# A change to a kernel

A Trainium2 kernel in raw Bass. Each change is traced through the code before it is run; then its result is given, and at the end why.

## The inputs

The reference program's inputs, by name, type and shape:

~~~text
x: float32 [32, 128, 256]
ctx_1024: float32 [32, 128, 256]
g_xattn: float32 [1]
g_ffn: float32 [1]
L0_xattn_Wi: float32 [256, 256]
L0_xattn_bi: float32 [256]
L0_xattn_Wg: float32 [256, 256]
L0_xattn_bg: float32 [256]
L0_xattn_A: float32 [256, 256]
L0_xattn_Bm: float32 [256, 256]
L0_xattn_Wo: float32 [256, 256]
L0_xattn_bo: float32 [256]
L0_xattn_decay: float32 [1, 16, 1]
L0_ffn_w_shared_in: float32 [256, 512]
L0_ffn_w_shared_out: float32 [256, 256]
L0_ffn_w1_shared: float32 [256, 512]
L0_ffn_w2: float32 [8, 256, 256]
L0_ffn_w_gate: float32 [256, 8]
L0_ffn_gate_bias: float32 [8]
~~~

## The kernel

This version passes the check below. Parts that the changes do not touch are left out, as marked.

~~~python
from contextlib import ExitStack
import concourse.bass as bass
from concourse import mybir
F32 = mybir.dt.float32
F32R = mybir.dt.float32r
F16 = mybir.dt.float16
U32 = mybir.dt.uint32
I32 = mybir.dt.int32
ALU = mybir.AluOpType
ACT = mybir.ActivationFunctionType
AX_X = mybir.AxisListType.X
P = 128
B, S, D = 32, 128, 256
KC = D // P
BLOCKS = P // 32
HEADS = 16
E = 8
STEPS = 8
HALVES = 2
J = STEPS // HALVES
TOK = STEPS * B
TILES = S // STEPS
EPS = 1e-5
WARMUP = 6
PSCALE = 256.0
XSCALE = 1024.0
HEADROOM = 32768.0
TINY = 1e-30
WO, SO, SH, W1, WGATE, W2 = range(6)
POW2 = 0x7F800000
ROUND = 8388608.0
CHUNKS = ((0, 4), (4, 4), (8, 4))
DENSE = 12
IDS = 8
def chunk_of(t):
    return next(q for q, (first, n) in enumerate(CHUNKS) if first <= t < first + n)
def last_of(q):
    return CHUNKS[q][0] + CHUNKS[q][1] - 1
def blocks_of(q):
    return 4 * CHUNKS[q][1] + E - 1
def words_of(q):
    return -(-blocks_of(q) // IDS)
def duos_of(q):
    return (blocks_of(q) + 1) // 2
def duos_before(q):
    return sum(duos_of(n) for n in range(q))
MOST_BLOCKS = max(blocks_of(q) for q in range(len(CHUNKS)))
MOST_WORDS = -(-MOST_BLOCKS // IDS)
RING = 4
PIECES = [0, 8, 16, MOST_BLOCKS]
IN_RING = [[sum(1 for n in range(duos_before(q + 1)) if n % RING == r) for r in range(RING)] for q in range(len(CHUNKS))]
def gated_layer(nc, x, ctx_in, g_xattn, g_ffn, Wi, bi, Wg, bg, A, Bm, Wo, bo, decay,
                w_shared_in, w_shared_out, w1_shared, w2, w_gate, gate_bias, out):
    with ExitStack() as stack:
        def sb(name, shape, dt=F32):
            return stack.enter_context(nc.sbuf_tensor(name, shape, dt))
        def two(name, shape, dt=F32):
            return [sb(f"{name}{n}", shape, dt) for n in range(2)]
        def one(name, shape, dt=F32):
            return [sb(name, shape, dt)] * 2
        def sem(name):
            return stack.enter_context(nc.semaphore(name))
# ... lines 63 to 136 left out
        hs_s = (sb("hs_hi", [P, KC, TOK], F16), sb("hs_lo", [P, KC, TOK], F16))
        hid_s = [(sb(f"hid_hi{n}", [P, KC, TOK], F16), sb(f"hid_lo{n}", [P, KC, TOK], F16)) for n in range(2)]
        hid_rows = [sb(f"hid_rows{n}", [P, HALVES, 2, D], F16) for n in range(6)]
        acc = [raw_sq[n] for n in ("Wi", "Wg", "Bm", "A")] + [WgT, BmT, raw_sq["Wo"], raw_sq["so"]] + raw_w2
        hid_t = [raw_wide[n][:, k, :].bitcast(F16).rearrange("p (k r) -> p k r", k=2 * KC) for n in ("sh", "w1") for k in range(KC)]
        y_sb = [squares[n][:, k, :] for n in ("sh", "w1") for k in range(KC)]
        yg = [sb(f"yg{n}", [P, HALVES, 2, D]) for n in range(4)]
        zeros = sb("zeros", [P, 2 * D], F16)
        ones16 = sb("ones16", [P, P], F16)
        upper = sb("upper", [P, P], F16)
        ones8 = sb("ones8", [P, E])
        block_at = sb("block_at", [1, MOST_WORDS * IDS])
        hots = [sb(f"hots{q}", [P, 2 * n, 2, E], F16) for q, (_, n) in enumerate(CHUNKS)]
# ... lines 150 to 154 left out
        near, rounded, needed, upto, before = (sb(n, [P, E]) for n in ("near", "rounded", "needed", "upto", "before"))
# ... lines 156 to 160 left out
        mix = sb("mix", [P, TILES, HALVES, 2])
        hrows = [nc.dram_tensor(f"hrows{n}", [MOST_BLOCKS * P, 2 * D], F16).ap() for n in range(2)]
        yrows = [nc.dram_tensor(f"yrows{n}", [MOST_BLOCKS * P, D], F32).ap() for n in range(2)]
# ... lines 164 to 193 left out
        rec = [stack.enter_context(nc.psum_tensor(f"rec{n}", [P, KC, TOK], F32)) for n in range(2)]
        bank = [stack.enter_context(nc.psum_tensor(f"bank{n}", [P, 512], F32)) for n in range(6)]
# ... lines 196 to 216 left out
        gt_ready, inp_ready, cn_ready = sem("gt_ready"), sem("inp_ready"), sem("cn_ready")
# ... lines 218 to 236 left out
        zeroed = [sem("zeroed0"), sem("zeroed1")]
        prefix_done, routing, routed = sem("prefix_done"), sem("routing"), sem("routed")
        scattered = sem("scattered")
        ht_in = [sem(f"ht_in{r}") for r in range(RING)]
        duo_done, y_ready = sem("duo_done"), sem("y_ready")
        y_out = [sem(f"y_out{r}") for r in range(RING)]
        gathered = [sem(f"gathered{r}") for r in range(4)]
        first_added, combined, mix_ready = sem("first_added"), sem("combined"), sem("mix_ready")
        top_ready, ld_ready, lt_ready = sem("top_ready"), sem("ld_ready"), sem("lt_ready")
        numden, rden_ready, ex_ready, esum_ready, rsum_ready, rsg_ready = (
            sem(n) for n in ("numden_ready", "rden_ready", "ex_ready", "esum_ready", "rsum_ready", "rsg_ready"))
        top_at_ready, chosen_ready, hot_ready, hot_w_ready, picked_ready, wts_ready = (
            sem(n) for n in ("top_at_ready", "chosen_ready", "hot_ready", "hot_w_ready", "picked_ready", "wts_ready"))
# ... lines 250 to 252 left out
        pair_used = [sem(f"pair_used{k}") for k in range(E)]
        BIASES = 16 * 2
        SMALL = 16 * 4
        B_WO, B_SO, B_INP, B_GATE, B_T2, B_LG, B_COUNT = 4, 0, 2, 3, 0, 3, 1
        B_SHA, B_SHB, B_W1A, B_W1B = 0, 1, 0, 1
        B_TX = [1, 1] + [2] * (TILES - 2)
        B_PAIR = [4, 1, 2, 5, 4, 5, 5, 1]
        def flat(t3):
            return t3.rearrange("p a b -> p (a b)")
        def halves(ap):
            return ap.rearrange("p (s b j) -> p s b j", s=HALVES, b=B)
        def by_time(ap):
            return ap.rearrange("p b (j s) -> p s b j", s=HALVES)
        def step_of(t3, t):
            return t3[:, :, :].rearrange("p c (s b j) -> p c s b j", s=HALVES, b=B)[:, :, t % HALVES, :, t // HALVES]
        class Static:
            static = True
            def n(self, m):
                return m + 1
            def steps(self, m, t):
                return STEPS * m + t
            def dma(self, m):
                return 16 * (m // 2 + 1)
            def dense(self, m):
                return DENSE <= m < TILES
            def nth(self, m):
                return m - DENSE + 1
            def pairs(self, m, n):
                return E * (m - DENSE) + n + 1
            def context(self, m):
                return 16 * BLOCKS * (m // 2 + 1)
            def has(self, m):
                return 0 <= m < TILES
            def tile(self, m):
                return m
        LAST = TILES + 3
        def run(eng, iteration):
            for i in range(1, LAST):
                iteration(i, first)
        AT = ([(i, slot) for i in (8, 9, 10, 12) for slot in (0, 2, 3, 5)] + [(13, slot) for slot in (0, 1, 2, 3, 5)]
              + [(14, slot) for slot in (0, 1, 2)] + [(16, slot) for slot in range(6) for _ in range(2)])
        DUOS = {}
        for n, at in enumerate(AT):
            DUOS.setdefault(at, []).append(n)
        START = [AT[duos_before(q)][0] for q in range(len(CHUNKS))]
        COMBINE = {12: (0,), 13: (1, 2), 14: (3,), 16: (4, 5), 17: (6, 7), 18: (8, 9, 10, 11)}
        def duo_bank(n, i, slot):
            if i < TILES:
                return bank[{0: 5, 1: 3, 2: 5, 3: 4, 5: 5}[slot]][:, :]
            return flat(rec[n % 2][:, :, :])
        def duo_chunk(n):
            q = next(q for q in range(len(CHUNKS)) if n < duos_before(q + 1))
            j = n - duos_before(q)
            return q, j, min(2, blocks_of(q) - 2 * j)
        def evacuated(i, slot):
            return max(n for at, ns in DUOS.items() if at <= (i, slot) for n in ns) + 1
        first = Static()
        block = stack.enter_context(nc.Block())
        @block.sync
        def _(sp):
            def part(t2):
                return t2[:, :].rearrange("(b j) e -> b j e", j=J)
            def load_x(m, k):
                sp.dma_start(x_sb[m % 2][:, :], x_tiles[k.tile(m)]).then_inc(x_in[m % 2], 16)
            def load_xr(i, k):
                sp.dma_start(xr_sb[i % 2][:, :], x_tiles[k.tile(i)]).then_inc(xr_in[i % 2], 16)
            def load_c(m, k):
                for i in range(BLOCKS):
                    sp.dma_start(c_sb[m % 2][32 * i:32 * (i + 1), :, :], c_tiles[k.tile(m), i]).then_inc(c_in[m % 2], 16)
            def square(n, w):
                sp.dma_start(raw_sq[n][:, :, :], w.rearrange("(k p) i -> p k i", p=P)).then_inc(load[n], 16)
# ... lines 324 to 352 left out
            def turn_rows(n):
                q, j, blocks = duo_chunk(n)
                if j == 0:
                    sp.wait_ge(scattered, 16 * 4 * (last_of(q) + 1))
                if n < RING:
                    sp.wait_ge(wide_lo, 3)
                else:
                    sp.wait_ge(duo_done, n - RING + 1)
                sp.dma_start_transpose(hid_t[n % RING][:, :, 0:blocks * P],
                                       hrows[q % 2][2 * P * j:2 * P * j + blocks * P, :]).then_inc(ht_in[n % RING], 16)
            def store_y(n):
                q, j, blocks = duo_chunk(n)
                if q >= 2 and j == 0:
                    for r in range(4):
                        sp.wait_ge(gathered[r], 64 * sum(1 for t in range(last_of(q - 2) + 1) if t % 4 == r))
                sp.wait_ge(y_ready, n + 1)
                sp.dma_start(yrows[q % 2][2 * P * j:2 * P * j + blocks * P, :].rearrange("(b p) d -> p b d", p=P),
                             y_sb[n % RING].rearrange("p (b d) -> p b d", d=D)[:, 0:blocks, :]).then_inc(y_out[n % RING], 16)
            def cleared(n, piece):
                if n == 0 and piece == 0:
                    sp.wait_ge(zeros_ready, 1)
                at = slice(PIECES[piece], PIECES[piece + 1])
                sp.dma_start(hrows[n].rearrange("(b p) d -> p b d", p=P)[:, at, :],
                             zeros[:, :].unsqueeze(1).to_broadcast([P, at.stop - at.start, 2 * D])).then_inc(zeroed[n], 16)
            def store_out(t):
                sp.wait_ge(combined, t + 1)
                sp.dma_start(o_tiles[t], acc[t][:, :, :].rearrange("p s d -> p (s d)")).then_inc(out_done[t % 2], 16)
            def iteration(i, k):
                m = i + 3
                if k.has(m):
                    sp.wait_ge(xn1_ready, k.n(m - 2))
                    load_x(m, k)
                m = i + 3
                if k.has(m):
                    sp.wait_ge(turned, k.n(m - 2))
                    load_c(m, k)
                if k.has(i):
                    if k.has(i - 2):
                        sp.wait_ge(x1_ready, k.n(i - 2))
                    load_xr(i, k)
                if i <= 6:
                    cleared((i - 1) // 3, (i - 1) % 3)
                for t in COMBINE.get(i - 1, ()):
                    store_out(t)
                for slot in range(STEPS):
                    for n in DUOS.get((i, slot), ()):
                        store_y(n)
                        if n + RING < duos_before(duo_chunk(n)[0] + 1):
                            turn_rows(n + RING)
                for q in range(len(CHUNKS)):
                    if i == START[q] - 1:
                        for n in range(RING):
                            turn_rows(duos_before(q) + n)
                if k.dense(i - 3):
                    sp.wait_ge(pair_used[E - 1], k.nth(i - 3))
                    sp.dma_start(o_tiles[i - 3], acc[i - 3][:, :, :].rearrange("p s d -> p (s d)")).then_inc(out_done[(i - 3) % 2], 16)
            run(sp, iteration)
            for t in COMBINE[LAST - 1]:
                store_out(t)
            for n in range(2):
                sp.wait_ge(out_done[n], 16 * (TILES // 2))
        @block.tensor
        def _(pe):
            def transposed(dst, src):
                for kr in range(KC):
                    for kc in range(KC):
                        last = pe.transpose(dst[:, kc * D + kr * P:kc * D + (kr + 1) * P],
                                            src[:, kr, kc * P:(kc + 1) * P], ident[:, :])
                return last
            def composed(dst, right):
                for kc in range(KC):
                    for mk in range(KC):
                        last = pe.matmul(dst[:, kc * D:(kc + 1) * D], raw_sq["Wi"][:, mk, kc * P:(kc + 1) * P],
                                         right[:, mk, :], start=(kc == 0 and mk == 0), stop=(mk == KC - 1),
                                         skip_group_check=True)
                return last
            def feature_product(dst, n, acts, start, col=0, done=None):
                w_hi, w_lo = split[n]
                a_hi, a_lo = acts
# ... lines 432 to 441 left out
            def token_product(dst, w, acts, s, start):
                a_hi, a_lo = acts
                first = start
                for kc in range(KC):
                    for a, part in ((a_hi, 0), (a_hi, 1), (a_lo, 0)):
                        last = pe.matmul(dst, a[:, kc, s * P:(s + 1) * P], w(part, kc), start=first,
                                         stop=(kc == KC - 1 and a is a_lo), skip_group_check=True)
                        first = False
                return last
# ... lines 451 to 466 left out
            def pair(n, m):
                q, s = n // 2, n % 2
                last = token_product(bank[B_PAIR[n]][:, :],
                                     lambda part, kc: split["w2"][part][:, kc, 2 * q:2 * q + 2, :].rearrange("p e c -> p (e c)"),
                                     hid_s[m % 2], s, True)
                last.then_inc(pair_done[n], 1)
# ... lines 473 to 532 left out
            def inp_product(a, k):
                if not k.has(a):
                    return
                if a == 1:
                    pe.wait_ge(inp_ready, k.n(0))
                pe.wait_ge(ret_hi, k.n(a))
                pe.wait_ge(ret_lo, k.n(a))
                feature_product(bank[B_INP], "inp", ret_s[a % 2], True).then_inc(inp_done, 1)
            def gate_product(a, k):
                if not k.has(a):
                    return
                if k.has(a - 1):
                    pe.wait_ge(gt_ready, k.n(a - 1))
                if k.has(a - 3):
                    pe.wait_ge(lg_ready, k.n(a - 3))
                if (a - 1, 1) in DUOS:
                    pe.wait_ge(y_ready, evacuated(a - 1, 1))
                feature_product(bank[B_GATE], "gate", ret_s[a % 2], True).then_inc(gate_done, 1)
            def addend_bm(a, k):
                if not k.has(a):
                    return
                pe.wait_ge(bias_in, k.n(a))
                rec_flat = flat(rec[a % 2][:, :, :])
                feature_product(rec_flat, "bm", ret_s[a % 2], False).then_inc(bm_done, 1)
            def addend_a(a, k):
                if not k.has(a):
                    return
                pe.wait_ge(cn_ready, k.n(a))
                for oc in range(KC):
                    for kc in range(KC):
                        last = pe.matmul(rec[a % 2][:, oc, :], whole_a[:, kc, oc * P:(oc + 1) * P], cn[a % 2][:, kc, :],
                                         start=False, stop=(kc == KC - 1), skip_group_check=True)
                last.then_inc(ac_done, 1)
# ... lines 566 to 630 left out
            def w1_part(d, col, dst, done, k):
                if k.dense(d):
                    feature_product(dst, "w1", xn2_s[d % 2], True, col=col).then_inc(done, 1)
                    return
                for s in range(HALVES):
                    last = token_product(dst[:, s * D:(s + 1) * D], lambda part, kc: split["w1"][part][:, kc, col:col + D],
                                         xn2_s[d % 2], s, s == 0)
                last.then_inc(done, 1)
            def duos_at(i, slot):
                for n in DUOS.get((i, slot), ()):
                    if n == 0:
                        pe.wait_ge(w2_lo, E)
                    if i >= TILES:
                        pe.wait_ge(st_ready, STEPS * TILES)
                        if AT[n - 2][0] >= TILES:
                            pe.wait_ge(y_ready, n - 1)
                    elif slot == 0:
                        if (i - 1, 5) in DUOS:
                            pe.wait_ge(y_ready, evacuated(i - 1, 5))
                    elif slot == 1:
                        pe.wait_ge(lg_ready, i - 1)
                    elif slot == 2:
                        pe.wait_ge(y_ready, evacuated(i, 0))
                    elif slot == 3:
                        pe.wait_ge(x1_ready, i)
                    else:
                        pe.wait_ge(y_ready, evacuated(i, 2))
                    duo(n, duo_bank(n, i, slot))
            def iteration(i, k):
# ... lines 660 to 671 left out
                if k.dense(e):
                    pe.wait_ge(pair_used[3], k.nth(e))
                    pair(5, e)
                recurrence(i, 1, k)
# ... lines 676 to 690 left out
                if k.dense(e):
                    pe.wait_ge(pair_used[5], k.nth(e))
                    pair(6, e)
                recurrence(i, 3, k)
# ... lines 695 to 705 left out
                if k.dense(e):
                    if k.has(d):
                        pe.wait_ge(hid_ready, k.n(d))
                    pe.wait_ge(pair_used[1], k.nth(e))
                    pair(7, e)
                recurrence(i, 4, k)
# ... lines 712 to 714 left out
                if k.dense(d):
                    if k.has(c):
                        pe.wait_ge(x1_ready, k.n(c))
                    if k.dense(e):
                        pe.wait_ge(pair_used[4], k.nth(e))
                    pe.wait_ge(hid_hi, k.n(d))
                    pe.wait_ge(hid_lo, k.n(d))
# ... lines 722 to 728 left out
                if k.dense(d):
                    if k.dense(e):
                        pe.wait_ge(pair_used[7], k.nth(e))
                    pair(1, d)
                    pe.wait_ge(inp_ready, min(k.n(a), TILES))
                    if k.dense(e):
                        pe.wait_ge(pair_used[2], k.nth(e))
                    pair(2, d)
                    if (i, 2) in DUOS and i < TILES:
                        pe.wait_ge(y_ready, evacuated(i, 2))
                    if k.dense(e):
                        pe.wait_ge(pair_used[6], k.nth(e))
                    pair(3, d)
                recurrence(i, 6, k)
                x_transposed(f, k)
                addend_a(a, k)
                if k.has(c):
# ... lines 746 to 750 left out
                if k.dense(d):
                    pe.wait_ge(pair_used[0], k.nth(d))
                    pair(4, d)
                recurrence(i, 7, k)
                if k.has(c):
# ... lines 756 to 762 left out
                    if k.dense(d):
                        pe.wait_ge(pair_used[1], k.nth(d))
                    feature_product(bank[B_SHB], "sh", xn2_s[c % 2], True, col=D).then_inc(sh_done, 1)
                    if c == 0:
                        pe.wait_ge(wide_lo, 2)
                    if k.has(a):
                        pe.wait_ge(gt_ready, k.n(a))
                    else:
                        pe.wait_ge(lg_ready, k.n(d))
                    for s in range(HALVES):
                        for kc in range(KC):
                            for v in xn2_s[c % 2]:
                                last = pe.matmul(bank[B_LG][:, s * 2 * E:(s + 1) * 2 * E], v[:, kc, s * P:(s + 1) * P],
                                                 wgate_s[:, kc, :], start=(s == 0 and kc == 0 and v is xn2_s[c % 2][0]),
                                                 stop=(kc == KC - 1 and v is xn2_s[c % 2][1]), skip_group_check=True)
                    last.then_inc(lg_done, 1)
            run(pe, iteration)
        @block.scalar
        def _(act):
            def tanh_step(i, t, k):
                if k.has(i):
                    if t == 0 and k.has(i - 2):
                        act.wait_ge(wo_done, k.n(i - 2))
                    act.wait_ge(sum_done, k.steps(i, t) + 1)
                    act.activation(step_of(state[i % 2], t), step_of(rec[i % 2], t), ACT.Tanh,
                                   scale=1.0 / PSCALE).then_inc(st_ready, 1)
# ... lines 789 to 799 left out
            def bias_set(a, k):
                if not k.has(a):
                    return
                if k.static and a == 0:
                    act.wait_ge(setup_dve, 6)
                if k.static and a == 1:
                    act.wait_ge(setup_dve, 7)
                if k.has(a - 2):
                    act.wait_ge(st_ready, k.steps(a - 2, STEPS))
                act.copy(flat(rec[a % 2][:, :, :]), flat(bm_bias[:, :, :])).then_inc(bias_in, 1)
            def wo_preset(c, k):
# ... lines 811 to 817 left out
                if (c, 3) in DUOS:
                    act.wait_ge(y_ready, evacuated(c, 3))
                if k.dense(c - 2):
                    act.wait_ge(pair_used[4], k.nth(c - 2))
                act.copy(bank[B_WO][:, :].rearrange("p (s d) -> p s d", s=HALVES),
                         bo_fold[:, :].unsqueeze(1).to_broadcast([P, HALVES, D])).then_inc(wo_bias, 1)
            def ret_high(a, k):
                if not k.has(a):
                    return
                act.wait_ge(ret_ready, k.n(a))
                if k.has(a - 1):
                    act.wait_ge(bm_done, k.n(a - 1))
                act.copy(flat(ret_s[a % 2][0][:, :, :]), flat(ret[a % 2][:, :, :])).then_inc(ret_hi, 1)
            def inp_biased(a, k):
                if not k.has(a):
                    return
                act.wait_ge(inp_done, k.n(a))
                if k.has(a - 1):
                    act.wait_ge(cn_ready, k.n(a - 1))
                for kc in range(KC):
                    last = act.activation(inp[a % 2][:, kc, :], bank[B_INP][:, kc * TOK:(kc + 1) * TOK],
                                          ACT.Identity, bias=cols[:, kc:kc + 1])
                last.then_inc(inp_ready, 1)
            def gate_tanh(a, k):
                if not k.has(a):
# ... lines 843 to 870 left out
            def w2_high(e):
                act.wait_ge(load["w2"], 16 * E)
                act.wait_ge(scale_chain, 20)
                act.mul(raw_w2[e][:, :, :], raw_w2[e][:, :, :], scale[:, W2:W2 + 1]).then_inc(scaled, 1)
                act.wait_ge(scaled, e + 4)
                act.copy(split["w2"][0][:, :, e, :], raw_w2[e][:, :, :]).then_inc(ffn2_hi, 1)
# ... lines 877 to 929 left out
            tanh_step(0, 7, first)
            def y_evacuated(i, slot):
                for n in DUOS.get((i, slot), ()):
                    act.wait_ge(duo_done, n + 1)
                    if n < RING:
                        act.wait_ge(wsum_done, 3)
                    else:
                        act.wait_ge(y_out[n % RING], 16 * (n // RING))
                    cols = slice(0, duo_chunk(n)[2] * D)
                    act.copy(y_sb[n % RING][:, cols], duo_bank(n, i, slot)[:, cols]).then_inc(y_ready, 1)
            def y_evacuated_at(i, spot):
                if i < TILES:
                    slots = {2: (0, 1), 3: (2,), 5: (3,), 6: (5,)}.get(spot, ())
                else:
                    slots = (spot - 1,)
                for slot in slots:
                    y_evacuated(i, slot)
            def iteration(i, k):
                a, c, d, f = i + 1, i - 1, i - 2, i + 2
# ... lines 949 to 971 left out
                tanh_step(i, 2, k)
                y_evacuated_at(i, 2)
                bias_set(a, k)
                if i == 1:
                    act.wait_ge(scaled, 3)
                    act.copy(flat(split["w1"][0][:, :, :]), flat(raw_wide["w1"][:, :, :])).then_inc(wide_hi, 1)
                if 3 <= i <= 6:
                    w2_high(2 * (i - 3))
                tanh_step(i, 3, k)
                inp_biased(a, k)
                if k.has(d):
                    act.wait_ge(hid_ready, k.n(d))
                    if k.dense(d):
                        if k.dense(d - 2):
                            act.wait_ge(pair_done[E - 1], k.nth(d - 2))
                        act.copy(flat(hid_s[d % 2][0][:, :, :]), flat(hid[:, :, :])).then_inc(hid_hi, 1)
                    else:
# ... lines 989 to 1014 left out
                tanh_step(i, 7, k)
                if k.has(c):
                    act.wait_ge(sha_done, k.n(c))
                    if k.has(c - 1):
                        act.wait_ge(hs_ready, k.n(c - 1))
                    act.activation(flat(sil_s[:, :, :]), bank[B_SHA][:, :], ACT.Silu, scale=in_un[:, 0:1]).then_inc(sil_s_ready, 1)
                if 3 <= i <= 6:
                    w2_high(2 * (i - 3) + 1)
            run(act, iteration)
        @block.vector
        def _(dve):
            def low(n, whole, hi, signal):
                dve.tensor_tensor(n, whole, hi.bitcast(F32) if hi.dtype == F32R else hi, ALU.subtract).then_inc(signal, 1)
            def weight_max(n, w, names):
                dve.wait_ge(load[n], names)
                dve.tensor_reduce(wmax[:, w:w + 1], {"Wo": raw_sq["Wo"], "so": raw_sq["so"], "sh": raw_wide["sh"], "w1": raw_wide["w1"],
                                                     "wgate": raw_wgate}[n][:, :, :].rearrange("p k d -> p (k d)"),
                                  AX_X, ALU.max, apply_absolute_value=True).then_inc(wmax_ready, 1)
            def expert_max(e):
                dve.wait_ge(load["w2"], 16 * E)
                dve.tensor_reduce(w2max[:, e:e + 1], flat(raw_w2[e][:, :, :]), AX_X, ALU.max,
                                  apply_absolute_value=True).then_inc(wmax_ready, 1)
            def power_scales(lo, hi, n, sums):
                cols = slice(lo, hi)
                dve.tensor_scalar(wsum[:, cols], sums[:, cols], TINY, None, ALU.max).then_inc(scale_chain, 1)
                dve.wait_ge(scale_chain, n + 1)
                dve.reciprocal(wsum[:, cols], wsum[:, cols]).then_inc(scale_chain, 1)
                dve.wait_ge(scale_chain, n + 2)
                dve.tensor_scalar(scale[:, cols].bitcast(I32), wsum[:, cols].bitcast(I32), POW2, None, ALU.bitwise_and).then_inc(scale_chain, 1)
                dve.wait_ge(scale_chain, n + 3)
                dve.tensor_scalar(scale[:, cols], scale[:, cols], HEADROOM, None, ALU.mult).then_inc(scale_chain, 1)
                dve.wait_ge(scale_chain, n + 4)
                dve.reciprocal(unscale[:, cols], scale[:, cols]).then_inc(scale_chain, 1)
# ... lines 1048 to 1065 left out
            def add_pair(n, m, k):
# ... lines 1067 to 1069 left out
                o = acc[m][:, s, :]
                dve.wait_ge(pair_done[n], k.nth(m))
                dve.wait_ge(acc_ready, k.n(m))
                if n >= 2:
                    dve.wait_ge(pair_used[n - 2], k.nth(m))
                dve.scalar_tensor_tensor(out=o, in0=bank[B_PAIR[n]][:, 0:D], scalar=wts[m % 2][:, s, 2 * q:2 * q + 1],
                                         in1=o, op0=ALU.mult, op1=ALU.add).then_inc(pair_half, 1)
                dve.wait_ge(pair_half, k.pairs(m, n))
                dve.scalar_tensor_tensor(out=o, in0=bank[B_PAIR[n]][:, D:2 * D], scalar=wts[m % 2][:, s, 2 * q + 1:2 * q + 2],
                                         in1=o, op0=ALU.mult, op1=ALU.add).then_inc(pair_used[n], 1)
            def combine_first(t):
                dve.wait_ge(gathered[t % 4], 64 * (t // 4 + 1))
                dve.wait_ge(mix_ready, t + 1)
                dve.wait_ge(acc_ready, t + 1)
                for s in range(HALVES):
                    last = dve.scalar_tensor_tensor(out=acc[t][:, s, :], in0=yg[t % 4][:, s, 0, :], scalar=mix[:, t, s, 0:1],
                                                    in1=acc[t][:, s, :], op0=ALU.mult, op1=ALU.add)
                last.then_inc(first_added, 1)
            def combine_second(t):
                dve.wait_ge(first_added, t + 1)
                for s in range(HALVES):
                    last = dve.scalar_tensor_tensor(out=acc[t][:, s, :], in0=yg[t % 4][:, s, 1, :], scalar=mix[:, t, s, 1:2],
                                                    in1=acc[t][:, s, :], op0=ALU.mult, op1=ALU.add)
                last.then_inc(combined, 1)
            def places(q):
                n, base = 2 * CHUNKS[q][1], 7 * q
                pre = bank[B_COUNT]
                dve.wait_ge(prefix_done, q + 1)
                dve.tensor_scalar(near[:, :], pre[:, n * E:(n + 1) * E], 1.0 / P, (P - 1) / (2.0 * P), ALU.mult, ALU.add).then_inc(routing, 1)
                dve.wait_ge(routing, base + 1)
                dve.tensor_scalar(rounded[:, :], near[:, :], ROUND, None, ALU.add).then_inc(routing, 1)
                dve.wait_ge(routing, base + 2)
                dve.tensor_scalar(needed[:, :], rounded[:, :], -ROUND, None, ALU.add).then_inc(routing, 1)
                dve.wait_ge(routing, base + 3)
                dve.tensor_tensor_scan(upto[:, :], ones8[:, :], needed[:, :], 0.0, ALU.mult, ALU.add).then_inc(routing, 1)
                dve.wait_ge(routing, base + 4)
                dve.tensor_tensor(before[:, :], upto[:, :], needed[:, :], ALU.subtract).then_inc(routing, 1)
                blocks = words_of(q) * IDS
                dve.wait_ge(pattern, 1)
                dve.tensor_tensor(reached[:, 0:blocks, :], block_at[:, 0:blocks].unsqueeze(2).to_broadcast([1, blocks, E]),
                                  upto[0:1, :].unsqueeze(1).to_broadcast([1, blocks, E]), ALU.is_ge).then_inc(routing, 1)
                dve.wait_ge(routing, base + 5)
                dve.scalar_tensor_tensor(out=place[:, 0:n, :], in0=before[:, :].unsqueeze(1).to_broadcast([P, n, E]), scalar=float(P),
                                         in1=pre[:, 0:n * E].rearrange("p (g e) -> p g e", g=n),
                                         op0=ALU.mult, op1=ALU.add).then_inc(routing, 1)
# ... lines 1115 to 1136 left out
            def context_turned(a, k):
                if not k.has(a):
                    return
                if k.has(a - 1):
                    dve.wait_ge(c2_ready, k.n(a - 1))
                dve.wait_ge(c_in[a % 2], k.context(a))
                dve.transpose(flat(c_turned[:, :, :]), flat(c_sb[a % 2][:, :, :])).then_inc(turned, 1)
            def scanned(a, k):
                if not k.has(a):
                    return
                dve.wait_ge(c2_ready, k.n(a))
                dve.tensor_tensor_scan(r[a % 2][:, :, :, :].rearrange("p c b t -> p (c b t)"),
                                       dmask[:, :, :, :].rearrange("p c b t -> p (c b t)"),
                                       c2[a % 2][:, :, :, :].rearrange("p c b t -> p (c b t)"),
                                       0.0, ALU.mult, ALU.add).then_inc(r_ready, 1)
# ... lines 1152 to 1162 left out
            def ret_low(a, k):
                if not k.has(a):
                    return
                dve.wait_ge(ret_hi, k.n(a))
                dve.wait_ge(ret_ready, k.n(a))
                if k.has(a - 1):
                    dve.wait_ge(bm_done, k.n(a - 1))
                low(flat(ret_s[a % 2][1][:, :, :]), flat(ret[a % 2][:, :, :]), flat(ret_s[a % 2][0][:, :, :]), ret_lo)
            def blend(a, k):
                if not k.has(a):
                    return
                dve.wait_ge(inp_ready, k.n(a))
                dve.wait_ge(gt_ready, k.n(a))
                if k.has(a - 1):
                    dve.wait_ge(ac_done, k.n(a - 1))
                dve.scalar_tensor_tensor(out=flat(cn[a % 2][:, :, :]), in0=flat(gt[a % 2][:, :, :]), scalar=-1.0,
                                         in1=flat(inp[a % 2][:, :, :]), op0=ALU.add, op1=ALU.mult).then_inc(cn_ready, 1)
            def projected(c, k):
                if not k.has(c):
                    return
                dve.wait_ge(wo_done, k.n(c))
                dve.wait_ge(xr_in[c % 2], k.dma(c))
                dve.scalar_tensor_tensor(out=x1[c % 2][:, :, :].rearrange("p s d -> p (s d)"), in0=bank[B_WO][:, :],
                                         scalar=unscale[:, WO:WO + 1], in1=xr_sb[c % 2][:, :],
                                         op0=ALU.mult, op1=ALU.add).then_inc(x1_ready, 1)
            def x_stats(f, k):
                if not k.has(f):
                    return
                dve.wait_ge(x_in[f % 2], k.dma(f))
                for s in range(HALVES):
                    last = dve.bn_stats(st1[f % 2][:, s, :], x_sb[f % 2][:, s * D:(s + 1) * D])
                last.then_inc(ln1_stats, 1)
            def x_aggregate(f, k):
                if not k.has(f):
                    return
                for s in range(HALVES):
                    last = dve.bn_aggr(mv1[f % 2][:, s, :], st1[f % 2][:, s, :])
                last.then_inc(ln1_aggr, 1)
            def x_variance(f, k):
                if not k.has(f):
                    return
                dve.wait_ge(ln1_aggr, k.n(f))
                dve.tensor_scalar(ve1[f % 2][:, :], mv1[f % 2][:, :, 1], EPS, None, ALU.add)
                dve.tensor_scalar(nm1[f % 2][:, :], mv1[f % 2][:, :, 0], -1.0, None, ALU.mult).then_inc(ln1_var, 1)
            def first_moments(f):
                x_stats(f, first)
                dve.wait_ge(ln1_stats, first.n(f))
                x_aggregate(f, first)
                x_variance(f, first)
# ... lines 1212 to 1294 left out
            def expert_scales():
                dve.wait_ge(wsum_done, 4)
                power_scales(W2, W2 + 1, 16, bank[5])
                dve.wait_ge(scale_chain, 21)
                dve.tensor_tensor(out_un[:, 1:2], unhidden[:, 1:2], unscale[:, W2:W2 + 1], ALU.mult).then_inc(scale_chain, 1)
                dve.wait_ge(scale_chain, 22)
                dve.tensor_tensor(tgf_un[:, :], out_un[:, 1:2], tgf, ALU.mult).then_inc(scale_chain, 1)
                dve.wait_ge(scale_chain, 23)
            def odds(d, k):
                if not k.has(d):
                    return
                dve.wait_ge(numden, k.n(d))
                dve.reciprocal(rden[:, :, :], den[:, :, :]).then_inc(rden_ready, 1)
                dve.wait_ge(rden_ready, k.n(d))
                dve.tensor_tensor(ex[:, :, :], num[:, :, :], rden[:, :, :], ALU.mult).then_inc(ex_ready, 1)
                dve.wait_ge(ex_ready, k.n(d))
                dve.tensor_reduce(esum[:, :], ex[:, :, :], AX_X, ALU.add).then_inc(esum_ready, 1)
# ... lines 1312 to 1500 left out
        def _(pool):
# ... lines 1502 to 1506 left out
            def low(n, whole, hi, signal):
                pool.tensor_tensor(n, whole, hi, ALU.subtract).then_inc(signal, 1)
            def x_rstd(f, k):
                if not k.has(f):
                    return
                pool.wait_ge(ln1_var, k.n(f))
                pool.tensor_tensor(rs1[f % 2][:, :], ve1[f % 2][:, :], minus_half[:, :], ALU.pow).then_inc(ln1_rstd, 1)
                pool.wait_ge(ln1_rstd, k.n(f))
                pool.tensor_tensor(nr1[f % 2][:, :], nm1[f % 2][:, :], rs1[f % 2][:, :], ALU.mult).then_inc(ln1_shift, 1)
            def w2_low(e):
                pool.wait_ge(ffn2_hi, e + 2)
                low(split["w2"][1][:, :, e, :], raw_w2[e][:, :, :], split["w2"][0][:, :, e, :], w2_lo)
# ... lines 1519 to 1544 left out
            low(flat(split["w1"][1][:, :, :]), flat(raw_wide["w1"][:, :, :]), flat(split["w1"][0][:, :, :]), wide_lo)
            def scatter(t, s, pick):
                q = chunk_of(t)
                if t == CHUNKS[q][0] and s == 0 and pick == 0:
                    pool.wait_ge(zeroed[q % 2], 16 * (len(PIECES) - 1))
                    pool.wait_ge(routed, 7 * q + 5)
                    if q >= 2:
                        for r in range(RING):
                            pool.wait_ge(ht_in[r], 16 * IN_RING[q - 2][r])
                at = (2 * (t - CHUNKS[q][0]) + s) * 2 + pick
                pool.indirect_dma_start(hrows[q % 2], bass.IndirectOffsetOnAxis(ap=slots_i[q][:, at:at + 1], axis=0),
                                        hid_rows[t % 6][:, s, :, :].rearrange("p a d -> p (a d)"), None,
                                        bounds_check=blocks_of(q) * P - 1, oob_is_err=False).then_inc(scattered, 16)
            def gather(t, s, pick):
                q = chunk_of(t)
                if t == CHUNKS[q][0] and s == 0 and pick == 0:
                    for r in range(RING):
                        pool.wait_ge(y_out[r], 16 * IN_RING[q][r])
                if t >= 4 and s == 0 and pick == 0:
                    pool.wait_ge(combined, t - 3)
                at = (2 * (t - CHUNKS[q][0]) + s) * 2 + pick
                pool.indirect_dma_start(yg[t % 4][:, s, pick, :], None, yrows[q % 2],
                                        bass.IndirectOffsetOnAxis(ap=slots_i[q][:, at:at + 1], axis=0),
                                        bounds_check=blocks_of(q) * P - 1, oob_is_err=False).then_inc(gathered[t % 4], 16)
            SCATTERS, GATHERS = {}, {}
            def spread(plan, tiles, spots):
                rows = [(t, s, pick) for t in tiles for s in range(HALVES) for pick in range(2)]
                for row, at in zip(rows, spots, strict=True):
                    plan.setdefault(at, []).append(row)
            def slots(*iterations, each=1):
                return [(i, t) for i in iterations for t in range(STEPS) for _ in range(each)]
            spread(SCATTERS, range(0, 4), slots(6, 7))
            spread(SCATTERS, range(4, 8), slots(10, 11))
            spread(GATHERS, range(0, 4), slots(12, 13))
            spread(SCATTERS, range(8, 12), slots(14, 15))
            spread(GATHERS, range(4, 8), slots(16, each=2))
            spread(GATHERS, range(8, 12), slots(17, each=2))
            def moves(i, t):
                if i < TILES and ((i, t) in SCATTERS or (i, t) in GATHERS):
                    pool.wait_ge(st_ready, STEPS * i + t + 1)
                for row in SCATTERS.get((i, t), ()):
                    scatter(*row)
                for row in GATHERS.get((i, t), ()):
                    gather(*row)
            def iteration(i, k):
                c, d, f = i - 1, i - 2, i + 2
                moves(i, 0)
                moves(i, 1)
                if k.has(d) and d < TILES - 1:
                    pool.wait_ge(hs_hi, k.n(d))
                    if k.has(d - 1):
                        pool.wait_ge(so_done, k.n(d - 1))
                    low(flat(hs_s[1][:, :, :]), flat(hs[:, :, :]), flat(hs_s[0][:, :, :]), hs_lo)
                moves(i, 2)
                x_rstd(f, k)
                moves(i, 3)
                if k.has(c):
                    pool.wait_ge(ln2_var, k.n(c))
                    pool.tensor_tensor(rs2[c % 2][:, :], ve2[c % 2][:, :], minus_half[:, :], ALU.pow).then_inc(ln2_rstd, 1)
                    pool.wait_ge(ln2_rstd, k.n(c))
                    pool.tensor_tensor(nr2[c % 2][:, :], nm2[c % 2][:, :], rs2[c % 2][:, :], ALU.mult).then_inc(ln2_shift, 1)
                if k.has(d) and d < TILES - 1:
                    pool.wait_ge(hid_hi, k.n(d))
                    if k.dense(d):
                        if k.dense(d - 2):
                            pool.wait_ge(pair_done[E - 1], k.nth(d - 2))
                        low(flat(hid_s[d % 2][1][:, :, :]), flat(hid[:, :, :]), flat(hid_s[d % 2][0][:, :, :]), hid_lo)
                    else:
                        low(hid_rows[d % 6][:, :, 1, :], hid[:, :, :], hid_rows[d % 6][:, :, 0, :], hid_lo)
                moves(i, 4)
                if 3 <= i <= 6:
                    w2_low(2 * (i - 3))
                    w2_low(2 * (i - 3) + 1)
                for t in range(5, STEPS):
                    moves(i, t)
            run(pool, iteration)
_INS = ["x", "ctx_1024", "g_xattn", "g_ffn", "L0_xattn_Wi", "L0_xattn_bi", "L0_xattn_Wg", "L0_xattn_bg", "L0_xattn_A",
        "L0_xattn_Bm", "L0_xattn_Wo", "L0_xattn_bo", "L0_xattn_decay", "L0_ffn_w_shared_in", "L0_ffn_w_shared_out",
        "L0_ffn_w1_shared", "L0_ffn_w2", "L0_ffn_w_gate", "L0_ffn_gate_bias"]
_OUTS = [((B, S, D), "float32")]
def kernel(**inputs):
# ... lines 1626 to 1631 left out
    for name in _INS:
        a = _np.ascontiguousarray(inputs[name])
        arrays[f"in_{name}_dram"] = a
        args.append(nc.dram_tensor(f"in_{name}_dram", a.shape, _mybir.dt.from_np(a.dtype), kind="ExternalInput").ap())
    for i, (shape, dtype) in enumerate(_OUTS):
        dt = _mybir.dt.from_np(_np.dtype(dtype))
        args.append(nc.dram_tensor(f"out_{i}_dram", shape, dt, kind="ExternalOutput").ap())
# ... lines 1639 to 1642 left out
~~~

## The check

Each version is built for the chip and then run in the instruction-level simulator with its race detector on. The run must end, and the outputs must be finite and agree with the reference within bounds. A version can fail by a data race, a semaphore race, a deadlock, NaN or inf, wrong values, a read of memory that it has not written, or a refusal by the build. The simulator fills memory that was never written with NaN and refuses most reads of bytes that still belong to an earlier tile.

## Change 1, to the kernel above

~~~diff
--- before.py
+++ after.py
@@ -29,8 +29,9 @@
 WO, SO, SH, W1, WGATE, W2 = range(6)
 POW2 = 0x7F800000
 ROUND = 8388608.0
-CHUNKS = ((0, 4), (4, 4), (8, 4))
-DENSE = 12
+CHUNKS = ((0, 3), (3, 4), (7, 4))
+DENSE = 11
+FETCHED = 6
 IDS = 8
 def chunk_of(t):
     return next(q for q, (first, n) in enumerate(CHUNKS) if first <= t < first + n)
@@ -140,7 +141,7 @@
         acc = [raw_sq[n] for n in ("Wi", "Wg", "Bm", "A")] + [WgT, BmT, raw_sq["Wo"], raw_sq["so"]] + raw_w2
         hid_t = [raw_wide[n][:, k, :].bitcast(F16).rearrange("p (k r) -> p k r", k=2 * KC) for n in ("sh", "w1") for k in range(KC)]
         y_sb = [squares[n][:, k, :] for n in ("sh", "w1") for k in range(KC)]
-        yg = [sb(f"yg{n}", [P, HALVES, 2, D]) for n in range(4)]
+        yg = [sb(f"yg{n}", [P, HALVES, 2, D]) for n in range(FETCHED)]
         zeros = sb("zeros", [P, 2 * D], F16)
         ones16 = sb("ones16", [P, P], F16)
         upper = sb("upper", [P, P], F16)
@@ -240,7 +241,7 @@
         ht_in = [sem(f"ht_in{r}") for r in range(RING)]
         duo_done, y_ready = sem("duo_done"), sem("y_ready")
         y_out = [sem(f"y_out{r}") for r in range(RING)]
-        gathered = [sem(f"gathered{r}") for r in range(4)]
+        gathered = [sem(f"gathered{r}") for r in range(FETCHED)]
         first_added, combined, mix_ready = sem("first_added"), sem("combined"), sem("mix_ready")
         top_ready, ld_ready, lt_ready = sem("top_ready"), sem("ld_ready"), sem("lt_ready")
         numden, rden_ready, ex_ready, esum_ready, rsum_ready, rsg_ready = (
@@ -289,15 +290,18 @@
         def run(eng, iteration):
             for i in range(1, LAST):
                 iteration(i, first)
-        AT = ([(i, slot) for i in (8, 9, 10, 12) for slot in (0, 2, 3, 5)] + [(13, slot) for slot in (0, 1, 2, 3, 5)]
-              + [(14, slot) for slot in (0, 1, 2)] + [(16, slot) for slot in range(6) for _ in range(2)])
+        AT = ([(i, slot) for i in (7, 8) for slot in (0, 1, 2, 3, 5)] + [(11, slot) for slot in (2, 3, 5)]
+              + [(12, slot) for slot in (0, 1, 2, 3, 5)] + [(13, slot) for slot in (0, 1, 2)] + [(14, 1)]
+              + [(15, slot) for slot in (1, 2, 4)] + [(16, slot) for slot in range(5) for _ in range(2)][:9])
         DUOS = {}
         for n, at in enumerate(AT):
             DUOS.setdefault(at, []).append(n)
         START = [AT[duos_before(q)][0] for q in range(len(CHUNKS))]
-        COMBINE = {12: (0,), 13: (1, 2), 14: (3,), 16: (4, 5), 17: (6, 7), 18: (8, 9, 10, 11)}
+        COMBINE = {11: (0,), 12: (1, 2), 16: (3, 4), 17: (5, 6), 18: (7, 8, 9, 10)}
         def duo_bank(n, i, slot):
             if i < TILES:
+                if i == TILES - 1:
+                    return bank[{1: 3, 2: 2, 4: 3}[slot]][:, :]
                 return bank[{0: 5, 1: 3, 2: 5, 3: 4, 5: 5}[slot]][:, :]
             return flat(rec[n % 2][:, :, :])
         def duo_chunk(n):
@@ -363,8 +367,8 @@
             def store_y(n):
                 q, j, blocks = duo_chunk(n)
                 if q >= 2 and j == 0:
-                    for r in range(4):
-                        sp.wait_ge(gathered[r], 64 * sum(1 for t in range(last_of(q - 2) + 1) if t % 4 == r))
+                    for r in range(FETCHED):
+                        sp.wait_ge(gathered[r], 64 * sum(1 for t in range(last_of(q - 2) + 1) if t % FETCHED == r))
                 sp.wait_ge(y_ready, n + 1)
                 sp.dma_start(yrows[q % 2][2 * P * j:2 * P * j + blocks * P, :].rearrange("(b p) d -> p b d", p=P),
                              y_sb[n % RING].rearrange("p (b d) -> p b d", d=D)[:, 0:blocks, :]).then_inc(y_out[n % RING], 16)
@@ -649,8 +653,16 @@
                             pe.wait_ge(y_ready, evacuated(i - 1, 5))
                     elif slot == 1:
                         pe.wait_ge(lg_ready, i - 1)
+                    elif i == TILES - 1 and slot == 2:
+                        pe.wait_ge(inp_ready, TILES)
+                        pe.wait_ge(pair_used[2], first.nth(i - 3))
+                    elif i == TILES - 1 and slot == 4:
+                        pe.wait_ge(y_ready, evacuated(i, 1))
+                    elif slot == 2 and (i, 0) in DUOS:
+                        pe.wait_ge(y_ready, evacuated(i, 0))
                     elif slot == 2:
-                        pe.wait_ge(y_ready, evacuated(i, 0))
+                        if (i - 1, 5) in DUOS:
+                            pe.wait_ge(y_ready, evacuated(i - 1, 5))
                     elif slot == 3:
                         pe.wait_ge(x1_ready, i)
                     else:
@@ -733,9 +745,9 @@
                     pe.wait_ge(inp_ready, min(k.n(a), TILES))
                     if k.dense(e):
                         pe.wait_ge(pair_used[2], k.nth(e))
-                    pair(2, d)
                     if (i, 2) in DUOS and i < TILES:
                         pe.wait_ge(y_ready, evacuated(i, 2))
+                    pair(2, d)
                     if k.dense(e):
                         pe.wait_ge(pair_used[6], k.nth(e))
                     pair(3, d)
@@ -769,6 +781,7 @@
                         pe.wait_ge(gt_ready, k.n(a))
                     else:
                         pe.wait_ge(lg_ready, k.n(d))
+                        pe.wait_ge(y_ready, evacuated(TILES - 1, 4))
                     for s in range(HALVES):
                         for kc in range(KC):
                             for v in xn2_s[c % 2]:
@@ -939,7 +952,7 @@
                     act.copy(y_sb[n % RING][:, cols], duo_bank(n, i, slot)[:, cols]).then_inc(y_ready, 1)
             def y_evacuated_at(i, spot):
                 if i < TILES:
-                    slots = {2: (0, 1), 3: (2,), 5: (3,), 6: (5,)}.get(spot, ())
+                    slots = {2: (0, 1), 3: (2,), 5: (3, 4), 6: (5,)}.get(spot, ())
                 else:
                     slots = (spot - 1,)
                 for slot in slots:
@@ -975,8 +988,8 @@
                 if i == 1:
                     act.wait_ge(scaled, 3)
                     act.copy(flat(split["w1"][0][:, :, :]), flat(raw_wide["w1"][:, :, :])).then_inc(wide_hi, 1)
-                if 3 <= i <= 6:
-                    w2_high(2 * (i - 3))
+                if 2 <= i <= 5:
+                    w2_high(2 * (i - 2))
                 tanh_step(i, 3, k)
                 inp_biased(a, k)
                 if k.has(d):
@@ -1018,8 +1031,8 @@
                     if k.has(c - 1):
                         act.wait_ge(hs_ready, k.n(c - 1))
                     act.activation(flat(sil_s[:, :, :]), bank[B_SHA][:, :], ACT.Silu, scale=in_un[:, 0:1]).then_inc(sil_s_ready, 1)
-                if 3 <= i <= 6:
-                    w2_high(2 * (i - 3) + 1)
+                if 2 <= i <= 5:
+                    w2_high(2 * (i - 2) + 1)
             run(act, iteration)
         @block.vector
         def _(dve):
@@ -1078,17 +1091,17 @@
                 dve.scalar_tensor_tensor(out=o, in0=bank[B_PAIR[n]][:, D:2 * D], scalar=wts[m % 2][:, s, 2 * q + 1:2 * q + 2],
                                          in1=o, op0=ALU.mult, op1=ALU.add).then_inc(pair_used[n], 1)
             def combine_first(t):
-                dve.wait_ge(gathered[t % 4], 64 * (t // 4 + 1))
+                dve.wait_ge(gathered[t % FETCHED], 64 * (t // FETCHED + 1))
                 dve.wait_ge(mix_ready, t + 1)
                 dve.wait_ge(acc_ready, t + 1)
                 for s in range(HALVES):
-                    last = dve.scalar_tensor_tensor(out=acc[t][:, s, :], in0=yg[t % 4][:, s, 0, :], scalar=mix[:, t, s, 0:1],
+                    last = dve.scalar_tensor_tensor(out=acc[t][:, s, :], in0=yg[t % FETCHED][:, s, 0, :], scalar=mix[:, t, s, 0:1],
                                                     in1=acc[t][:, s, :], op0=ALU.mult, op1=ALU.add)
                 last.then_inc(first_added, 1)
             def combine_second(t):
                 dve.wait_ge(first_added, t + 1)
                 for s in range(HALVES):
-                    last = dve.scalar_tensor_tensor(out=acc[t][:, s, :], in0=yg[t % 4][:, s, 1, :], scalar=mix[:, t, s, 1:2],
+                    last = dve.scalar_tensor_tensor(out=acc[t][:, s, :], in0=yg[t % FETCHED][:, s, 1, :], scalar=mix[:, t, s, 1:2],
                                                     in1=acc[t][:, s, :], op0=ALU.mult, op1=ALU.add)
                 last.then_inc(combined, 1)
             def places(q):
@@ -1560,12 +1573,12 @@
                 if t == CHUNKS[q][0] and s == 0 and pick == 0:
                     for r in range(RING):
                         pool.wait_ge(y_out[r], 16 * IN_RING[q][r])
-                if t >= 4 and s == 0 and pick == 0:
-                    pool.wait_ge(combined, t - 3)
+                if t >= FETCHED and s == 0 and pick == 0:
+                    pool.wait_ge(combined, t - FETCHED + 1)
                 at = (2 * (t - CHUNKS[q][0]) + s) * 2 + pick
-                pool.indirect_dma_start(yg[t % 4][:, s, pick, :], None, yrows[q % 2],
+                pool.indirect_dma_start(yg[t % FETCHED][:, s, pick, :], None, yrows[q % 2][0:blocks_of(q) * P, :],
                                         bass.IndirectOffsetOnAxis(ap=slots_i[q][:, at:at + 1], axis=0),
-                                        bounds_check=blocks_of(q) * P - 1, oob_is_err=False).then_inc(gathered[t % 4], 16)
+                                        bounds_check=blocks_of(q) * P - 1, oob_is_err=False).then_inc(gathered[t % FETCHED], 16)
             SCATTERS, GATHERS = {}, {}
             def spread(plan, tiles, spots):
                 rows = [(t, s, pick) for t in tiles for s in range(HALVES) for pick in range(2)]
@@ -1573,18 +1586,24 @@
                     plan.setdefault(at, []).append(row)
             def slots(*iterations, each=1):
                 return [(i, t) for i in iterations for t in range(STEPS) for _ in range(each)]
-            spread(SCATTERS, range(0, 4), slots(6, 7))
-            spread(SCATTERS, range(4, 8), slots(10, 11))
-            spread(GATHERS, range(0, 4), slots(12, 13))
-            spread(SCATTERS, range(8, 12), slots(14, 15))
-            spread(GATHERS, range(4, 8), slots(16, each=2))
-            spread(GATHERS, range(8, 12), slots(17, each=2))
+            spread(SCATTERS, range(0, 3), slots(5, 6)[:12])
+            spread(SCATTERS, range(3, 7), slots(9, 10))
+            spread(GATHERS, range(0, 3), slots(11, 12)[:12])
+            spread(SCATTERS, range(7, 11), slots(13, 14))
+            spread(GATHERS, range(3, 5), slots(15))
+            spread(GATHERS, range(5, 7), slots(16))
+            spread(GATHERS, range(7, 11), slots(17, each=2))
+            def landed(t, s):
+                n = 4 * t + 2 * s - 1
+                pool.wait_ge(gathered[n // 4 % FETCHED], 64 * (n // 4 // FETCHED) + 16 * (n % 4 + 1))
             def moves(i, t):
                 if i < TILES and ((i, t) in SCATTERS or (i, t) in GATHERS):
                     pool.wait_ge(st_ready, STEPS * i + t + 1)
                 for row in SCATTERS.get((i, t), ()):
                     scatter(*row)
                 for row in GATHERS.get((i, t), ()):
+                    if i >= TILES and row[2] == 0:
+                        landed(*row[:2])
                     gather(*row)
             def iteration(i, k):
                 c, d, f = i - 1, i - 2, i + 2
@@ -1612,9 +1631,9 @@
                     else:
                         low(hid_rows[d % 6][:, :, 1, :], hid[:, :, :], hid_rows[d % 6][:, :, 0, :], hid_lo)
                 moves(i, 4)
-                if 3 <= i <= 6:
-                    w2_low(2 * (i - 3))
-                    w2_low(2 * (i - 3) + 1)
+                if 2 <= i <= 5:
+                    w2_low(2 * (i - 2))
+                    w2_low(2 * (i - 2) + 1)
                 for t in range(5, STEPS):
                     moves(i, t)
             run(pool, iteration)
~~~

### Trace

1. The diff, in its order.
   - CHUNKS becomes (0,3),(3,4),(7,4); DENSE 11; FETCHED 6.
   - `yg` and the `gathered` semaphores go from 4 to 6.
   - AT, COMBINE and `duo_bank` change (banks 3, 2, 3 at i = 15).
   - `store_y` waits over FETCHED.
   - PE: waits of `duos_at` for slots 2 and 4; `pair(2, d)` moves behind a `y_ready` wait; the logits (bank 3) gain `y_ready`.
   - ACT: slot 4 is evacuated at spot 5; `w2_high` starts at i = 2.
   - DVE: the combines index by FETCHED.
   - Pool: `gather` has a new modulus and a sliced `yrows`; new plans, `landed`, and `w2_low` from i = 2.

2. Counts. `blocks_of` gives 19, 23, 23; duos are 10, 12, 12, so 34 in all. AT has 10 + 3 + 5 + 3 + 1 = 22, then 3 + 9 = 12, so 34. Chunk boundaries fall at n = 10, at (11,2), and n = 22, at (15,1). START = [7, 11, 15]. The `strict=True` zips pair 12/12, 16/16, 12/12, 16/16, 8/8, 8/8, 16/16. COMBINE covers tiles 0 to 10, and `k.dense(i - 3)` stores 11 to 15 at i = 14 to 18, so each `out_done` reaches 16*8.

3. Is bank 5 free at each duo? (7,2) and (8,2) wait for `evacuated(i, 0)`, (8,0) for `evacuated(7, 5)`, (12,0) for `evacuated(11, 5)`. (11,2) meets neither condition and waits on nothing printed here; the earlier tenant is duo 9 at (8,5). SP's `store_y(9)` waits `y_ready` 10 before `turn_rows(10)` is issued at the end of i = 10. The head of `duo` is left out, but the matmuls must read what that transpose lands, and the passing (12,0) has the same shape. Independently, ACT's copy of duo 9 sits in strict FIFO ahead of the tanhs of i = 9 and 10, which the recurrence consumes. Ordered.

4. Bank 3. Slot 1 waits `lg_ready` i-1, at i = 7 value 6, which is the logits of tile 5 issued at i = 6. `gate_product(a)` waits `evacuated(a - 1, 1)` whenever (a-1,1) is in DUOS, which covers the new i = 7, 8, 12. At i = 15, a = 16 has no gate. Duo 22 takes bank 3 after `lg_ready` 14, and duo 24 at slot 4 waits `evacuated(15, 1)` = 23. The logits of tile 14 wait `evacuated(15, 4)` = 25. The three tenants are serial.

5. Bank 2 at (15,2). Former tenants are inp(15) and pair 2 of tile 12. The waits are `inp_ready` 16 and `pair_used[2]` nth(12) = 2, exactly pair(2,12) issued at i = 14. The last x transpose is f = 15 at i = 13, ahead of inp(15). Afterwards `pair(2, 13)` comes behind `y_ready` 24; that is what the moved call buys.

6. Could those waits close a cycle? PE already needs `pair_used[3]` nth(12) before pair(5,12), ahead of recurrence(15,1). Whether DVE adds pair 2 before pair 3 is in left-out lines; numeric order would satisfy slot 2 at once. For the moved `pair(2, d)`, ACT evacuates slot 2 at spot 3, waiting on `duo_done` and `y_out`, neither of which needs pair 2. No cycle in the printed lines.

7. Bank 4. Duos at slot 3 occur at 7, 8, 11, 12, all before dense d = 11 starts at i = 13. `wo_preset` waits `evacuated(c, 3)`. The old layout kept the same distance (13 against 14).

8. i = 16. Duos 25 and 26 share slot 0 in rec[1] and rec[0] after `st_ready` 128; `AT[n - 2][0] >= TILES` first holds at n = 27, waiting `y_ready` 26. Duo 33 sits at slot 4, evacuated at spot 5. ACT's duo 29 waits `y_out[1]` 112 = 16*7, from duos 1, 5, ..., 25. Turn 29 follows store 25. The ring flows.

9. Scatters. Tile 2 has its low part written by Pool at i = 4 and is scattered from (6,0). The only direct gate is `st_ready` 49. The single `hid` is refilled for tile 3, so DVE has to be past tile 2's `hid_lo` before `hid_ready` 4, which ACT awaits at i = 5 before tanh(6,0). Overwrites: tile 9 reuses slot 3 at i = 11, while tile 3 is scattered at (9,0..3); tile 6 reuses slot 0 at i = 8 against (5,0..3). The guard on ACT is among left-out lines; distances are not below the passing ones for a guard derived from chunks. `turn_rows(22)` waits 64*11 = 704, all issued by (14,7).

10. DRAM. hrows[0] is cleared in all 23 blocks by i = 3, and the first scatter waits 48. Chunk 2 waits `ht_in` for chunk 0. yrows[0] in chunk 0 has 19 blocks written (duo 9 writes one). Would the gather touch blocks 19 to 22, never written? The slice `0:blocks_of(q) * P` excludes them. `store_y(22)` waits gathered[0..2] at 64, tiles 0 to 2, before overwriting.

11. `yg` ring. Tile 6 waits combined 1, 7 waits 2, 8 waits 3, 9 waits 4, 10 waits 5: each is the tile six earlier. DVE combines 3 and 4 at i = 16, and Pool needs them at i = 17, so it can progress. DVE's threshold for tile 7 is 128 on gathered[1].

12. `landed`. (5,0): n = 19, gathered[4] at 64. (5,1): n = 21, gathered[5] at 32. (7,0): n = 27, gathered[0] at 128. (10,1): n = 41, gathered[4] at 64 + 32 = 96. Is 32 an ambiguous partial count? The two s = 1 gathers come later on the same Pool queue, behind this wait, so only two 16s can supply it. This respects the Trainium skill's DMA page, which warns about DMAs in flight sharing a semaphore.

13. The w2 move. `w2_high(0)` at i = 2 needs `scale_chain` 20 before tanh(2,3), and `scaled` 4. DVE's call of `expert_scales` and PE's fourth weight sum are left out. If DVE called it only in i = 3, ACT would stall DVE for ever; the printed lines do not decide this. `w2_low(1)` at Pool i = 2 waits for ACT's end of i = 2, the same relation as formerly at i = 3. Duo 0 at (7,0) waits `w2_lo` 8, finished at i = 5.

14. Space. `yg` grows by 2 * 4096 B = 8 KiB per partition; the total cannot be formed. Routing for chunk 0 now occurs one iteration earlier, keeping last_of + 3 for the first scatter, provided left-out calls derive from CHUNKS.

15. Weighing. No printed line yields a fault. The riskiest new access is duo 23 in bank 2 at (15,2), closed by `pe.wait_ge(pair_used[2], first.nth(i - 3))` together with `inp_ready` 16. What remains is the unseen time of `expert_scales` (a hang) and SBUF space (a refusal). The forecast is a pass.

Verdict before the run: it passes the check (chance of passing: 78 in 100).

### Result

The version passed the check. It also gave the right result on a Trainium2 chip.

## Why change 1 passed

A near version failed with a semaphore race:

~~~text
SemaphoreRace: Pool (I-11006) waits for semaphore $211 gathered4 >= 48, which can be met by Pool (I-10991) (incremented it to 16), Pool (I-10995) (incremented it to 32), Pool (I-10999) (incremented it to 48) and also by Pool (I-10995) (incremented it to 32), Pool (I-10999) (incremented it to 48), Pool (I-11003) (incremented it to 64): on hardware the wait may pass after either.
~~~

From that version to this one:

~~~diff
--- before.py
+++ after.py
@@ -1577,5 +1577,5 @@
                     pool.wait_ge(combined, t - FETCHED + 1)
                 at = (2 * (t - CHUNKS[q][0]) + s) * 2 + pick
-                pool.indirect_dma_start(yg[t % FETCHED][:, s, pick, :], None, yrows[q % 2],
+                pool.indirect_dma_start(yg[t % FETCHED][:, s, pick, :], None, yrows[q % 2][0:blocks_of(q) * P, :],
                                         bass.IndirectOffsetOnAxis(ap=slots_i[q][:, at:at + 1], axis=0),
                                         bounds_check=blocks_of(q) * P - 1, oob_is_err=False).then_inc(gathered[t % FETCHED], 16)
@@ -1594,6 +1594,6 @@
             spread(GATHERS, range(5, 7), slots(16))
             spread(GATHERS, range(7, 11), slots(17, each=2))
-            def two_ago(t, s, pick):
-                n = 4 * t + 2 * s + pick - 2
+            def landed(t, s):
+                n = 4 * t + 2 * s - 1
                 pool.wait_ge(gathered[n // 4 % FETCHED], 64 * (n // 4 // FETCHED) + 16 * (n % 4 + 1))
             def moves(i, t):
@@ -1603,6 +1603,6 @@
                     scatter(*row)
                 for row in GATHERS.get((i, t), ()):
-                    if i >= TILES:
-                        two_ago(*row)
+                    if i >= TILES and row[2] == 0:
+                        landed(*row[:2])
                     gather(*row)
             def iteration(i, k):
~~~

The place most easily broken is Pool waiting on its own gathers while others on the same semaphore are in flight. For the first gather of tile 5, `landed(5, 0)` gives n = 19, so Pool waits `gathered[4]` >= 64. Tile 4 issues exactly four gathers of 16, so 64 needs all of them. For s = 1, n = 4t + 1: the wait asks for 32 above the tile's base, when only the two s = 0 gathers are issued. At (10, 1) that is 64 + 32 = 96.

The near version computed `n = 4 * t + 2 * s + pick - 2`. At (5, 0, 0), n = 18, a wait for 48 on `gathered4` while all four gathers, I-10991 to I-11003, had been issued. The message lists two sets of three that can supply 48, so I-10991 need not have landed.

The deciding rule is in the message and agrees with the DMA page: DMAs finish independently, and increments in flight on one semaphore, where nothing orders them, do not say which has landed. `row[2] == 0` and `- 1` put every wait at the full count of what has been issued on that semaphore. The ring is safe through `pool.wait_ge(combined, t - FETCHED + 1)`: tile 6 returns to semaphore 0 only after tile 0 is combined, hence after `gathered[0]` reached 64.

The trace in hindsight. The forecast was right. Step 12 decided it: it computed 64 at (5,0), 32 at (5,1), 128 at (7,0) and 96 at (10,1), and asked whether a partial count could be met by a later gather. Its answer, that the s = 1 gathers sit behind the wait, is the near version's missing property. Step 11's combined counts 1 to 5 recount correctly.

Steps 3, 5, 6, 9, 13 and 14 leaned on left-out lines: the head of `duo`, the body of `x_transposed` (its bank table `B_TX` is printed), DVE's pair order, the guard on `hid_rows`, the place of `expert_scales`, and the routing calls. The pass settles the open doubts of a hang from `expert_scales` and of a refusal for SBUF space.

To carry over. When a queue throttles itself by waiting on a semaphore that several of its own DMAs increment, count the DMAs already issued on that semaphore at each wait: the threshold must equal their full sum, unless the increments it leaves out are ordered after those it counts, since otherwise a smaller one does not tell which have landed.
